# A change to a kernel

A Trainium2 kernel in Tile. Each change is traced through the code before it is run; then its result is given, and at the end why.

## The inputs

The reference program's inputs, by name, type and shape:

~~~text
L0_attn_a_x: float32 [8, 512, 256]
L0_attn_a_W_q: float32 [256, 256]
L0_attn_a_W_k: float32 [256, 256]
L0_attn_a_W_v: float32 [256, 256]
L0_attn_b_q_w: float32 [16, 64, 256]
L0_attn_b_q_b: float32 [16, 1, 64]
L0_attn_b_k_w: float32 [16, 64, 256]
L0_attn_b_k_b: float32 [16, 1, 64]
L0_attn_b_v_w: float32 [16, 64, 256]
L0_attn_b_v_b: float32 [16, 1, 64]
L0_attn_b_l_w: float32 [256, 1024]
L0_attn_b_l_b: float32 [1, 256]
L0_ffn_W_r: float32 [256, 256]
L0_ffn_W_k: float32 [256, 256]
L0_ffn_W_v: float32 [256, 256]
L0_ffn_mu_r: float32 [256]
L0_ffn_mu_k: float32 [256]
~~~

## The kernel

This version passes the check below.

~~~python
from contextlib import ExitStack
import concourse.bass as bass
import concourse.tile as tile
from concourse import mybir
from concourse._compat import with_exitstack
from concourse.masks import make_identity
F32 = mybir.dt.float32
AF = mybir.ActivationFunctionType
ALU = mybir.AluOpType
AX = mybir.AxisListType
P = 128
B, S, D = 8, 512, 256
H, HD = 16, 64
NT = S // P
KC = D // P
NP = H // 2
LN_EPS = 1e-5
NORM_EPS = 1e-12
@with_exitstack
def kernel_body(ctx: ExitStack, tc: tile.TileContext, a: dict, out: bass.AP):
    nc = tc.nc
    const = ctx.enter_context(tc.tile_pool(name="const", bufs=1))
    res = ctx.enter_context(tc.tile_pool(name="res", bufs=4))
    one = ctx.enter_context(tc.tile_pool(name="one", bufs=1))
    two = ctx.enter_context(tc.tile_pool(name="two", bufs=2))
    small = ctx.enter_context(tc.tile_pool(name="small", bufs=4))
    vpool = ctx.enter_context(tc.tile_pool(name="vpool", bufs=3))
    epool = ctx.enter_context(tc.tile_pool(name="epool", bufs=6))
    cpool = ctx.enter_context(tc.tile_pool(name="cpool", bufs=9))
    ps_sc = ctx.enter_context(tc.tile_pool(name="ps_sc", bufs=2, space=bass.MemoryType.PSUM))
    ps_cx = ctx.enter_context(tc.tile_pool(name="ps_cx", bufs=1, space=bass.MemoryType.PSUM))
    ps_mm = ctx.enter_context(tc.tile_pool(name="ps_mm", bufs=3, space=bass.MemoryType.PSUM))
    x = {}
    def load_x(b):
        x[b] = res.tile([P, NT, D], F32, tag="x", name=f"x_{b}")
        nc.sync.dma_start(out=x[b], in_=a["x"][b].rearrange("(t p) d -> p t d", p=P))
    def weight(name, shape, queue):
        t = const.tile(shape, F32, tag=name, name=name)
        queue.dma_start(out=t, in_=a[name])
        return t
    load_x(0)
    wkv = weight("wkv", [P, KC, 2 * D], nc.scalar)
    wq = weight("wq", [P, KC, D], nc.sync)
    mu = weight("mu", [P, 2, KC], nc.gpsimd)
    fr = weight("fr", [P, KC, D], nc.scalar)
    fk = weight("fk", [P, KC, D], nc.sync)
    fv = weight("fv", [P, KC, D], nc.scalar)
    qb = weight("qb", [P, NP], nc.gpsimd)
    kb = weight("kb", [P, NP], nc.gpsimd)
    vb = const.tile([P, H * HD], F32, tag="vb", name="vb")
    nc.gpsimd.dma_start(out=vb, in_=a["vb"].partition_broadcast(P))
    lb = const.tile([P, 1, D], F32, tag="lb", name="lb")
    nc.gpsimd.dma_start(out=lb[:, 0, :], in_=a["lb"].partition_broadcast(P))
    av = weight("av", [P, KC, H * HD], nc.sync)
    ak = weight("ak", [P, KC, H * HD], nc.scalar)
    aq = weight("aq", [P, KC, H * HD], nc.sync)
    load_x(1)
    al = weight("al", [P, NP, D], nc.scalar)
    ident = const.tile([P, P], F32, tag="ident", name="ident")
    make_identity(nc, ident)
    mean_s = const.tile([P, P], F32, tag="mean_s", name="mean_s")
    nc.gpsimd.memset(mean_s, 1.0 / S)
    neg_half = const.tile([P, 2 * NT], F32, tag="neg_half", name="neg_half")
    nc.gpsimd.memset(neg_half, -0.5)
    qb8 = const.tile([P, NP], F32, tag="qb8", name="qb8")
    nc.vector.tensor_scalar(qb8, qb, HD**-0.5, None, ALU.mult)
    def bank(name):
        return ps_mm.tile([P, 512], F32, tag="mm", name=name)
    def normed_t(src, name, dst, at):
        mv = small.tile([P, NT, 2], F32, tag="mv", name=f"mv_{name}")
        for t in range(NT):
            st = small.tile([P, 6], F32, tag="st", name=f"st_{name}_{t}")
            nc.vector.bn_stats(st, src[:, t, :])
            nc.vector.bn_aggr(mv[:, t, :], st)
        rstd = small.tile([P, NT], F32, tag="rstd", name=f"rstd_{name}")
        nc.gpsimd.tensor_scalar(rstd, mv[:, :, 1], LN_EPS, 1.0, ALU.add, ALU.mult)
        nc.gpsimd.tensor_tensor(rstd, rstd, neg_half[:, :NT], ALU.pow)
        yield
        xn = one.tile([P, NT, D], F32, tag="xn", name=f"xn_{name}")
        for t in range(NT):
            nc.vector.tensor_scalar(
                xn[:, t, :], src[:, t, :], mv[:, t, 0:1], rstd[:, t : t + 1],
                ALU.subtract, ALU.mult,
            )
        yield
        for kc in range(KC):
            ps = bank(f"tr_{name}_{kc}")
            for t in range(NT):
                nc.tensor.transpose(
                    ps[:, t * P : (t + 1) * P], xn[:, t, kc * P : (kc + 1) * P], ident
                )
            if kc % 2 == 0:
                nc.scalar.copy(dst[:, kc, at : at + S], ps)
            else:
                nc.vector.tensor_copy(dst[:, kc, at : at + S], ps)
        yield
    def rows(name, lhs, rhs, tp):
        ps = bank(name)
        for u in range(2):
            t = 2 * tp + u
            n = len(lhs)
            for i in range(n):
                nc.tensor.matmul(
                    ps[:, u * D : (u + 1) * D],
                    lhsT=lhs[i][:, t * P : (t + 1) * P],
                    rhs=rhs[:, i, :],
                    start=(i == 0),
                    stop=(i == n - 1),
                )
        return ps
    def ffn(xb, name):
        xp = one.tile([P, KC, S + 1], F32, tag="xp", name=f"xp_{name}")
        nc.gpsimd.memset(xp[:, :, 0:1], 0.0)
        yield from normed_t(xb, name, xp, 1)
        xr = one.tile([P, KC, S], F32, tag="xr", name=f"xr_{name}")
        xk = one.tile([P, KC, S], F32, tag="xk", name=f"xk_{name}")
        nc.gpsimd.tensor_tensor(xr, xp[:, :, 1 : S + 1], xp[:, :, 0:S], ALU.subtract)
        for i, dst in ((1, xk), (0, xr)):
            for kc in range(KC):
                nc.vector.scalar_tensor_tensor(
                    dst[:, kc, :], xr[:, kc, :], mu[:, i, kc : kc + 1], xp[:, kc, 0:S],
                    ALU.mult, ALU.add,
                )
        yield
        r = two.tile([P, NT, D], F32, tag="er", name=f"r_{name}")
        for tp in range(NT // 2):
            ps = rows(f"r_{name}_{tp}", [xr[:, kc, :] for kc in range(KC)], fr, tp)
            rt = r[:, 2 * tp : 2 * tp + 2, :].rearrange("p t d -> p (t d)")
            nc.scalar.activation(rt, ps, AF.Exp, scale=-1.0)
            nc.gpsimd.tensor_scalar(rt, rt, 1.0, 1.0, ALU.add, ALU.mult)
            nc.vector.reciprocal(rt, rt)
            yield
        ka = two.tile([P, KC, S], F32, tag="ka", name=f"ka_{name}")
        for dc in range(KC):
            ps = bank(f"k_{name}_{dc}")
            for kc in range(KC):
                nc.tensor.matmul(
                    ps, lhsT=fk[:, kc, dc * P : (dc + 1) * P], rhs=xk[:, kc, :],
                    start=(kc == 0), stop=(kc == KC - 1),
                )
            rl = two.tile([P, S], F32, tag="rl", name=f"rl_{name}_{dc}")
            nc.scalar.activation(rl, ps, AF.Relu)
            nc.vector.tensor_mul(ka[:, dc, :], ps, rl)
            yield
        for tp in range(NT // 2):
            ps = rows(f"o_{name}_{tp}", [ka[:, kc, :] for kc in range(KC)], fv, tp)
            rt = r[:, 2 * tp : 2 * tp + 2, :].rearrange("p t d -> p (t d)")
            xt = xb[:, 2 * tp : 2 * tp + 2, :].rearrange("p t d -> p (t d)")
            nc.vector.tensor_mul(rt, ps, rt)
            nc.gpsimd.tensor_tensor(xt, xt, rt, ALU.add)
            yield
    xta, vh = {}, {}
    def front(b):
        xb = x[b]
        xt = two.tile([P, KC, S], F32, tag="xt", name=f"xt_{b}")
        yield from normed_t(xb, f"a{b}", xt, 0)
        ss = small.tile([P, 2, NT], F32, tag="ss", name=f"ss_{b}")
        kv = two.tile([P, NT, D], F32, tag="ka", name=f"kv_{b}")
        qs = two.tile([P, NT, D], F32, tag="er", name=f"qs_{b}")
        for t in range(NT):
            ps = bank(f"kv_{b}_{t}")
            for kc in range(KC):
                nc.tensor.matmul(
                    ps, lhsT=xt[:, kc, t * P : (t + 1) * P], rhs=wkv[:, kc, :],
                    start=(kc == 0), stop=(kc == KC - 1),
                )
            vs = two.tile([P, D], F32, tag="av", name=f"av_{b}_{t}")
            nc.scalar.copy(vs, ps[:, D:])
            sq = two.tile([P, D], F32, tag="sq", name=f"sqk_{b}_{t}")
            nc.scalar.activation(sq, ps[:, :D], AF.Square, accum_out=ss[:, 0, t : t + 1])
            nc.vector.tensor_mul(kv[:, t, :], ps[:, :D], vs)
            yield
        for tp in range(NT // 2):
            ps = rows(f"q_{b}_{tp}", [xt[:, kc, :] for kc in range(KC)], wq, tp)
            for u in range(2):
                t = 2 * tp + u
                sq = two.tile([P, D], F32, tag="sq", name=f"sqq_{b}_{t}")
                nc.scalar.activation(
                    sq, ps[:, u * D : (u + 1) * D], AF.Square, accum_out=ss[:, 1, t : t + 1]
                )
            nc.scalar.copy(qs[:, 2 * tp : 2 * tp + 2, :].rearrange("p t d -> p (t d)"), ps)
            yield
        rn = small.tile([P, 2, NT], F32, tag="rn", name=f"rn_{b}")
        nc.gpsimd.tensor_scalar(rn, ss, NORM_EPS**2, 1.0, ALU.max, ALU.mult)
        rnf = rn.rearrange("p a t -> p (a t)")
        nc.gpsimd.tensor_tensor(rnf, rnf, neg_half, ALU.pow)
        yield
        ps = bank(f"gf_{b}")
        for t in range(NT):
            mk = two.tile([P, P], F32, tag="mk", name=f"mk_{b}_{t}")
            nc.vector.tensor_scalar(mk, mean_s, rn[:, 0, t : t + 1], None, ALU.mult)
            nc.tensor.matmul(
                ps[:, :D], lhsT=mk, rhs=kv[:, t, :], start=(t == 0), stop=(t == NT - 1)
            )
        gf = two.tile([P, D], F32, tag="gf", name=f"gf_{b}")
        nc.scalar.copy(gf, ps[:, :D])
        yield
        for t in range(NT):
            nc.vector.scalar_tensor_tensor(
                qs[:, t, :], qs[:, t, :], rn[:, 1, t : t + 1], gf, ALU.mult, ALU.mult
            )
        nc.gpsimd.tensor_tensor(xb, xb, qs, ALU.add)
        yield
        yield from ffn(xb, f"f{b}")
        xta[b] = two.tile([P, KC, S], F32, tag="xt", name=f"xta_{b}")
        yield from normed_t(xb, f"n{b}", xta[b], 0)
        nc.gpsimd.tensor_tensor(xb, xb, lb.to_broadcast([P, NT, D]), ALU.add)
        for half in range(2):
            v = vpool.tile([P, NT, 512], F32, tag="v", name=f"v_{b}_{half}")
            vh[b, half] = v
            cols = slice(half * 512, half * 512 + 512)
            for t in range(NT):
                ps = bank(f"v_{b}_{half}_{t}")
                for kc in range(KC):
                    nc.tensor.matmul(
                        ps, lhsT=xta[b][:, kc, t * P : (t + 1) * P], rhs=av[:, kc, cols],
                        start=(kc == 0), stop=(kc == KC - 1),
                    )
                nc.vector.tensor_tensor(v[:, t, :], ps, vb[:, cols], ALU.add)
                if t % 2:
                    yield
    ctxt = {}
    def tail(b):
        xb = x[b]
        for tp in range(NT // 2):
            ps = rows(f"y_{b}_{tp}", [ctxt[b, p] for p in range(NP)], al, tp)
            xt = xb[:, 2 * tp : 2 * tp + 2, :].rearrange("p t d -> p (t d)")
            nc.vector.tensor_tensor(xt, ps, xt, ALU.add)
            yield
        yield from ffn(xb, f"g{b}")
        nc.sync.dma_start(out=out[b].rearrange("(t p) d -> p t d", p=P), in_=xb)
    qk, es, sums, vsc, cps = {}, {}, {}, {}, {}
    def project(g):
        b, p = divmod(g, NP)
        cols = slice(p * P, (p + 1) * P)
        kt = two.tile([P, S], F32, tag="kt", name=f"kt_{g}")
        qt = two.tile([P, S], F32, tag="qt", name=f"qt_{g}")
        for w, dst in ((ak, kt), (aq, qt)):
            ps = bank(f"qk_{g}")
            for kc in range(KC):
                nc.tensor.matmul(
                    ps, lhsT=w[:, kc, cols], rhs=xta[b][:, kc, :],
                    start=(kc == 0), stop=(kc == KC - 1),
                )
            if dst is kt:
                nc.vector.tensor_scalar(kt, ps, kb[:, p : p + 1], None, ALU.add)
            else:
                nc.scalar.activation(
                    qt, ps, AF.Identity, bias=qb8[:, p : p + 1], scale=HD**-0.5
                )
            yield
        qk[g] = (kt, qt)
    def scores(g, c):
        kt, qt = qk[g]
        if c == 0:
            sums[g] = small.tile([P, NT, 2], F32, tag="sums", name=f"sums_{g}")
        ps = ps_sc.tile([P, 2, S], F32, tag="sc", name=f"sc_{g}_{c}")
        for j in range(2):
            hs = slice(j * HD, (j + 1) * HD)
            nc.tensor.matmul(
                ps[:, j, :], lhsT=kt[hs, c * P : (c + 1) * P], rhs=qt[hs, :],
                start=True, stop=True,
            )
        nm = small.tile([P, 2], F32, tag="nm", name=f"nm_{g}_{c}")
        nc.vector.tensor_reduce(nm, ps, AX.X, ALU.max, negate=True)
        e = epool.tile([P, 2, S], F32, tag="e", name=f"e_{g}_{c}")
        for j in range(2):
            nc.scalar.activation(
                e[:, j, :], ps[:, j, :], AF.Exp, bias=nm[:, j : j + 1],
                accum_out=sums[g][:, c, j : j + 1],
            )
        es[g, c] = e
    def scale_v(g):
        b, p = divmod(g, NP)
        rs = small.tile([P, NT, 2], F32, tag="rs", name=f"rs_{g}")
        nc.vector.reciprocal(rs, sums[g])
        vs = two.tile([P, NT, 2, HD], F32, tag="vs", name=f"vs_{g}")
        cols = slice((p % 4) * P, (p % 4 + 1) * P)
        nc.gpsimd.tensor_tensor(
            vs,
            vh[b, p // 4][:, :, cols].rearrange("p t (j d) -> p t j d", j=2),
            rs.unsqueeze(3).to_broadcast([P, NT, 2, HD]),
            ALU.mult,
        )
        vsc[g] = vs
    def context(g, c):
        if c == 0:
            cps[g] = ps_cx.tile([P, S], F32, tag="cx", name=f"cx_{g}")
        for j in range(2):
            nc.tensor.matmul(
                cps[g][j * HD : (j + 1) * HD, :], lhsT=vsc[g][:, c, j, :],
                rhs=es[g, c][:, j, :], start=(c == 0), stop=(c == NT - 1),
            )
        if c == NT - 1:
            b, p = divmod(g, NP)
            ctxt[b, p] = cpool.tile([P, S], F32, tag="ctx", name=f"ctx_{g}")
            nc.scalar.copy(ctxt[b, p], cps[g])
    def drain(steps):
        for _ in steps:
            pass
    def background(b):
        if b > 0:
            yield from tail(b - 1)
        if b + 1 < B:
            yield from front(b + 1)
    drain(front(0))
    drain(project(0))
    for c in range(NT):
        scores(0, c)
    drain(project(1))
    scale_v(0)
    STEPS = 41
    SLOTS = 6 * NT
    for b in range(B):
        if b + 2 < B:
            load_x(b + 2)
        fill = background(b)
        done = 0
        for p in range(NP):
            g = b * NP + p
            ahead = project(g + 2) if g + 2 < B * NP else iter(())
            if p == 6:
                drain(fill)
            for c in range(NT):
                if g + 1 < B * NP:
                    scores(g + 1, c)
                context(g, c)
                next(ahead, None)
                while done * SLOTS < STEPS * (p * NT + c + 1):
                    next(fill, None)
                    done += 1
            drain(ahead)
            if g + 1 < B * NP:
                scale_v(g + 1)
        drain(fill)
    drain(tail(B - 1))
def kernel(**inputs):
    import numpy as np
    import concourse.bacc as bacc
    from concourse.bass_utils import run_bass_kernel_spmd
    i = {k: np.asarray(v) for k, v in inputs.items()}
    def chunks(w):
        return np.ascontiguousarray(w.reshape(-1, P, w.shape[1]).transpose(1, 0, 2))
    def per_row(v):
        return np.ascontiguousarray(v.reshape(-1, P).T)
    A, F, T = "L0_attn_a_", "L0_ffn_", "L0_attn_b_"
    heads = {k: i[T + k + "_w"].reshape(H * HD, D).T for k in "qkv"}
    arrays = {
        "x": np.ascontiguousarray(i[A + "x"]),
        "wkv": chunks(np.concatenate([i[A + "W_k"].T, i[A + "W_v"].T], axis=1)),
        "wq": chunks(i[A + "W_q"].T),
        "fr": chunks(i[F + "W_r"].T),
        "fk": chunks(i[F + "W_k"].T),
        "fv": chunks(i[F + "W_v"].T),
        "mu": np.ascontiguousarray(
            np.stack([per_row(i[F + "mu_r"]), per_row(i[F + "mu_k"])], axis=1)
        ),
        "aq": chunks(heads["q"]),
        "ak": chunks(heads["k"]),
        "av": chunks(heads["v"]),
        "qb": per_row(i[T + "q_b"]),
        "kb": per_row(i[T + "k_b"]),
        "vb": np.ascontiguousarray(i[T + "v_b"].reshape(-1)),
        "al": chunks(i[T + "l_w"].T),
        "lb": np.ascontiguousarray(i[T + "l_b"].reshape(-1)),
    }
    nc = bacc.Bacc("TRN2", target_bir_lowering=False, num_devices=1)
    args = {
        k: nc.dram_tensor(f"in_{k}", v.shape, mybir.dt.from_np(v.dtype), kind="ExternalInput").ap()
        for k, v in arrays.items()
    }
    out = nc.dram_tensor("out_0", (B, S, D), F32, kind="ExternalOutput").ap()
    with tile.TileContext(nc) as tc:
        kernel_body(tc, args, out)
    r = run_bass_kernel_spmd(nc, [{f"in_{k}": v for k, v in arrays.items()}], core_ids=[0])
    return r.results[0]["out_0"]
~~~

## The check

Each version is built for the chip and then run in the instruction-level simulator with its race detector on. The run must end, and the outputs must be finite and agree with the reference within bounds. A version can fail by a data race, a semaphore race, a deadlock, NaN or inf, wrong values, a read of memory that it has not written, or a refusal by the build. The simulator fills memory that was never written with NaN and refuses most reads of bytes that still belong to an earlier tile. Tile gives a tile its slot at its first write; tiles of one tag take their slots in the order in which the code first writes them, while other ready work may be reordered; a deadlock over slots is found when the kernel is built.

## Change 1, to the kernel above

~~~diff
--- before.py
+++ after.py
@@ -14,48 +14,102 @@
 NT = S // P
 KC = D // P
 NP = H // 2
+PB = 2 * NP
 LN_EPS = 1e-5
 NORM_EPS = 1e-12
+BANK = 1.72
+ATT = 3.8
+class Steps:
+    def __init__(self, gen, due, now):
+        self.gen, self.due = gen, due
+        self.advance(now)
+    def advance(self, now):
+        step = next(self.gen, None)
+        self.live = step is not None
+        if self.live:
+            self.cost, wait, self.gate = step
+            self.ready = now + wait
+class Order:
+    def __init__(self):
+        self.chains, self.now, self.period = [], 0.0, -1
+    def add(self, gen, due):
+        self.chains.append(Steps(gen, due, self.now))
+    def run(self, c):
+        self.now = max(self.now, c.ready) + c.cost
+        c.advance(self.now)
+        if not c.live:
+            self.chains.remove(c)
+    def able(self):
+        a = [c for c in self.chains if c.ready <= self.now and c.gate <= self.period]
+        return min(a, key=lambda c: c.due) if a else None
+    def fill(self, budget, most=99):
+        start = self.now
+        while most:
+            c = self.able()
+            if c is None or (c.cost and self.now - start + c.cost / 2 > budget):
+                break
+            most -= c.cost > 0
+            self.run(c)
+        return self.now - start
+    def until(self, period):
+        while True:
+            late = [c for c in self.chains if c.due < period]
+            if not late:
+                return
+            c = self.able()
+            if c is None or c not in late:
+                c = min(late, key=lambda c: (c.ready, c.due))
+            self.run(c)
+    def finish(self):
+        self.period = 10**6
+        while self.chains:
+            self.run(self.able() or min(self.chains, key=lambda c: c.ready))
 @with_exitstack
 def kernel_body(ctx: ExitStack, tc: tile.TileContext, a: dict, out: bass.AP):
     nc = tc.nc
     const = ctx.enter_context(tc.tile_pool(name="const", bufs=1))
-    res = ctx.enter_context(tc.tile_pool(name="res", bufs=4))
+    res = ctx.enter_context(tc.tile_pool(name="res", bufs=5))
     one = ctx.enter_context(tc.tile_pool(name="one", bufs=1))
     two = ctx.enter_context(tc.tile_pool(name="two", bufs=2))
     small = ctx.enter_context(tc.tile_pool(name="small", bufs=4))
-    vpool = ctx.enter_context(tc.tile_pool(name="vpool", bufs=3))
     epool = ctx.enter_context(tc.tile_pool(name="epool", bufs=6))
-    cpool = ctx.enter_context(tc.tile_pool(name="cpool", bufs=9))
+    cpool = ctx.enter_context(tc.tile_pool(name="cpool", bufs=8))
     ps_sc = ctx.enter_context(tc.tile_pool(name="ps_sc", bufs=2, space=bass.MemoryType.PSUM))
     ps_cx = ctx.enter_context(tc.tile_pool(name="ps_cx", bufs=1, space=bass.MemoryType.PSUM))
     ps_mm = ctx.enter_context(tc.tile_pool(name="ps_mm", bufs=3, space=bass.MemoryType.PSUM))
+    ctx.enter_context(tc.manual_schedule())
     x = {}
-    def load_x(b):
+    def load_x(b, split=False):
         x[b] = res.tile([P, NT, D], F32, tag="x", name=f"x_{b}")
-        nc.sync.dma_start(out=x[b], in_=a["x"][b].rearrange("(t p) d -> p t d", p=P))
+        rows = a["x"][b].rearrange("(t p) d -> p t d", p=P)
+        if split:
+            for t in range(NT):
+                nc.sync.dma_start(out=x[b][:, t, :], in_=rows[:, t, :])
+        else:
+            nc.sync.dma_start(out=x[b], in_=rows)
     def weight(name, shape, queue):
         t = const.tile(shape, F32, tag=name, name=name)
         queue.dma_start(out=t, in_=a[name])
         return t
-    load_x(0)
+    load_x(0, split=True)
     wkv = weight("wkv", [P, KC, 2 * D], nc.scalar)
-    wq = weight("wq", [P, KC, D], nc.sync)
+    wq = weight("wq", [P, KC, D], nc.scalar)
     mu = weight("mu", [P, 2, KC], nc.gpsimd)
+    fk = weight("fk", [P, KC, D], nc.sync)
     fr = weight("fr", [P, KC, D], nc.scalar)
-    fk = weight("fk", [P, KC, D], nc.sync)
-    fv = weight("fv", [P, KC, D], nc.scalar)
+    fv = weight("fv", [P, KC, D], nc.sync)
     qb = weight("qb", [P, NP], nc.gpsimd)
     kb = weight("kb", [P, NP], nc.gpsimd)
+    ak = weight("ak", [P, KC, H * HD], nc.scalar)
+    aq = weight("aq", [P, KC, H * HD], nc.sync)
+    load_x(1)
+    av = weight("av", [P, KC, H * HD], nc.scalar)
     vb = const.tile([P, H * HD], F32, tag="vb", name="vb")
     nc.gpsimd.dma_start(out=vb, in_=a["vb"].partition_broadcast(P))
     lb = const.tile([P, 1, D], F32, tag="lb", name="lb")
     nc.gpsimd.dma_start(out=lb[:, 0, :], in_=a["lb"].partition_broadcast(P))
-    av = weight("av", [P, KC, H * HD], nc.sync)
-    ak = weight("ak", [P, KC, H * HD], nc.scalar)
-    aq = weight("aq", [P, KC, H * HD], nc.sync)
-    load_x(1)
-    al = weight("al", [P, NP, D], nc.scalar)
+    al = weight("al", [P, NP, D], nc.sync)
+    load_x(2)
     ident = const.tile([P, P], F32, tag="ident", name="ident")
     make_identity(nc, ident)
     mean_s = const.tile([P, P], F32, tag="mean_s", name="mean_s")
@@ -64,9 +118,11 @@
     nc.gpsimd.memset(neg_half, -0.5)
     qb8 = const.tile([P, NP], F32, tag="qb8", name="qb8")
     nc.vector.tensor_scalar(qb8, qb, HD**-0.5, None, ALU.mult)
+    order = Order()
     def bank(name):
         return ps_mm.tile([P, 512], F32, tag="mm", name=name)
-    def normed_t(src, name, dst, at):
+    def normed_t(src, name, dst, at, wait):
+        yield 0, wait, 0
         mv = small.tile([P, NT, 2], F32, tag="mv", name=f"mv_{name}")
         for t in range(NT):
             st = small.tile([P, 6], F32, tag="st", name=f"st_{name}_{t}")
@@ -75,14 +131,14 @@
         rstd = small.tile([P, NT], F32, tag="rstd", name=f"rstd_{name}")
         nc.gpsimd.tensor_scalar(rstd, mv[:, :, 1], LN_EPS, 1.0, ALU.add, ALU.mult)
         nc.gpsimd.tensor_tensor(rstd, rstd, neg_half[:, :NT], ALU.pow)
-        yield
+        yield 0, 4.6, 0
         xn = one.tile([P, NT, D], F32, tag="xn", name=f"xn_{name}")
         for t in range(NT):
             nc.vector.tensor_scalar(
                 xn[:, t, :], src[:, t, :], mv[:, t, 0:1], rstd[:, t : t + 1],
                 ALU.subtract, ALU.mult,
             )
-        yield
+        yield 1.1, 2.0, 0
         for kc in range(KC):
             ps = bank(f"tr_{name}_{kc}")
             for t in range(NT):
@@ -93,45 +149,42 @@
                 nc.scalar.copy(dst[:, kc, at : at + S], ps)
             else:
                 nc.vector.tensor_copy(dst[:, kc, at : at + S], ps)
-        yield
     def rows(name, lhs, rhs, tp):
         ps = bank(name)
+        n = len(lhs)
         for u in range(2):
             t = 2 * tp + u
-            n = len(lhs)
             for i in range(n):
                 nc.tensor.matmul(
                     ps[:, u * D : (u + 1) * D],
                     lhsT=lhs[i][:, t * P : (t + 1) * P],
-                    rhs=rhs[:, i, :],
+                    rhs=rhs[i],
                     start=(i == 0),
                     stop=(i == n - 1),
                 )
         return ps
-    def ffn(xb, name):
+    def chunks_of(w):
+        return [w[:, kc, :] for kc in range(KC)]
+    def ffn(xb, name, wait):
         xp = one.tile([P, KC, S + 1], F32, tag="xp", name=f"xp_{name}")
         nc.gpsimd.memset(xp[:, :, 0:1], 0.0)
-        yield from normed_t(xb, name, xp, 1)
-        xr = one.tile([P, KC, S], F32, tag="xr", name=f"xr_{name}")
+        yield from normed_t(xb, name, xp, 1, wait)
+        xr = two.tile([P, KC, S], F32, tag="xr", name=f"xr_{name}")
         xk = one.tile([P, KC, S], F32, tag="xk", name=f"xk_{name}")
-        nc.gpsimd.tensor_tensor(xr, xp[:, :, 1 : S + 1], xp[:, :, 0:S], ALU.subtract)
+        for kc in range(KC):
+            nc.gpsimd.tensor_tensor(
+                xr[:, kc, :], xp[:, kc, 1 : S + 1], xp[:, kc, 0:S], ALU.subtract
+            )
+        yield 0, 2.2, 0
         for i, dst in ((1, xk), (0, xr)):
             for kc in range(KC):
                 nc.vector.scalar_tensor_tensor(
                     dst[:, kc, :], xr[:, kc, :], mu[:, i, kc : kc + 1], xp[:, kc, 0:S],
                     ALU.mult, ALU.add,
                 )
-        yield
-        r = two.tile([P, NT, D], F32, tag="er", name=f"r_{name}")
-        for tp in range(NT // 2):
-            ps = rows(f"r_{name}_{tp}", [xr[:, kc, :] for kc in range(KC)], fr, tp)
-            rt = r[:, 2 * tp : 2 * tp + 2, :].rearrange("p t d -> p (t d)")
-            nc.scalar.activation(rt, ps, AF.Exp, scale=-1.0)
-            nc.gpsimd.tensor_scalar(rt, rt, 1.0, 1.0, ALU.add, ALU.mult)
-            nc.vector.reciprocal(rt, rt)
-            yield
         ka = two.tile([P, KC, S], F32, tag="ka", name=f"ka_{name}")
         for dc in range(KC):
+            yield BANK, 1.9 * (dc == 0), 0
             ps = bank(f"k_{name}_{dc}")
             for kc in range(KC):
                 nc.tensor.matmul(
@@ -140,24 +193,30 @@
                 )
             rl = two.tile([P, S], F32, tag="rl", name=f"rl_{name}_{dc}")
             nc.scalar.activation(rl, ps, AF.Relu)
-            nc.vector.tensor_mul(ka[:, dc, :], ps, rl)
-            yield
+            nc.vector.scalar_tensor_tensor(ka[:, dc, :], ps, 0.5, rl, ALU.mult, ALU.mult)
+        r = two.tile([P, NT, D], F32, tag="r", name=f"r_{name}")
         for tp in range(NT // 2):
-            ps = rows(f"o_{name}_{tp}", [ka[:, kc, :] for kc in range(KC)], fv, tp)
+            yield BANK, 0, 0
+            ps = rows(f"r_{name}_{tp}", chunks_of(xr), chunks_of(fr), tp)
+            rt = r[:, 2 * tp : 2 * tp + 2, :].rearrange("p t d -> p (t d)")
+            nc.scalar.activation(rt, ps, AF.Tanh, scale=0.5)
+        for tp in range(NT // 2):
+            yield BANK, 0, 0
+            ps = rows(f"o_{name}_{tp}", chunks_of(ka), chunks_of(fv), tp)
             rt = r[:, 2 * tp : 2 * tp + 2, :].rearrange("p t d -> p (t d)")
             xt = xb[:, 2 * tp : 2 * tp + 2, :].rearrange("p t d -> p (t d)")
-            nc.vector.tensor_mul(rt, ps, rt)
+            nc.vector.scalar_tensor_tensor(rt, rt, 1.0, ps, ALU.add, ALU.mult)
             nc.gpsimd.tensor_tensor(xt, xt, rt, ALU.add)
-            yield
     xta, vh = {}, {}
     def front(b):
         xb = x[b]
-        xt = two.tile([P, KC, S], F32, tag="xt", name=f"xt_{b}")
-        yield from normed_t(xb, f"a{b}", xt, 0)
+        xt = one.tile([P, KC, S], F32, tag="xt", name=f"xt_{b}")
+        yield from normed_t(xb, f"a{b}", xt, 0, 0)
         ss = small.tile([P, 2, NT], F32, tag="ss", name=f"ss_{b}")
-        kv = two.tile([P, NT, D], F32, tag="ka", name=f"kv_{b}")
-        qs = two.tile([P, NT, D], F32, tag="er", name=f"qs_{b}")
+        kv = one.tile([P, NT, D], F32, tag="kv", name=f"kv_{b}")
+        qs = one.tile([P, NT, D], F32, tag="qs", name=f"qs_{b}")
         for t in range(NT):
+            yield BANK, 1.2 * (t == 0), 0
             ps = bank(f"kv_{b}_{t}")
             for kc in range(KC):
                 nc.tensor.matmul(
@@ -169,9 +228,9 @@
             sq = two.tile([P, D], F32, tag="sq", name=f"sqk_{b}_{t}")
             nc.scalar.activation(sq, ps[:, :D], AF.Square, accum_out=ss[:, 0, t : t + 1])
             nc.vector.tensor_mul(kv[:, t, :], ps[:, :D], vs)
-            yield
         for tp in range(NT // 2):
-            ps = rows(f"q_{b}_{tp}", [xt[:, kc, :] for kc in range(KC)], wq, tp)
+            yield BANK, 0, 0
+            ps = rows(f"q_{b}_{tp}", chunks_of(xt), chunks_of(wq), tp)
             for u in range(2):
                 t = 2 * tp + u
                 sq = two.tile([P, D], F32, tag="sq", name=f"sqq_{b}_{t}")
@@ -179,79 +238,86 @@
                     sq, ps[:, u * D : (u + 1) * D], AF.Square, accum_out=ss[:, 1, t : t + 1]
                 )
             nc.scalar.copy(qs[:, 2 * tp : 2 * tp + 2, :].rearrange("p t d -> p (t d)"), ps)
-            yield
         rn = small.tile([P, 2, NT], F32, tag="rn", name=f"rn_{b}")
         nc.gpsimd.tensor_scalar(rn, ss, NORM_EPS**2, 1.0, ALU.max, ALU.mult)
         rnf = rn.rearrange("p a t -> p (a t)")
         nc.gpsimd.tensor_tensor(rnf, rnf, neg_half, ALU.pow)
-        yield
+        yield 0, 5.0, 0
+        nc.vector.tensor_scalar(kv[:, 0, :], kv[:, 0, :], rn[:, 0, 0:1], None, ALU.mult)
+        for t in range(1, NT):
+            nc.vector.scalar_tensor_tensor(
+                kv[:, 0, :], kv[:, t, :], rn[:, 0, t : t + 1], kv[:, 0, :], ALU.mult, ALU.add
+            )
+        yield 0.43, 2.2, 0
         ps = bank(f"gf_{b}")
-        for t in range(NT):
-            mk = two.tile([P, P], F32, tag="mk", name=f"mk_{b}_{t}")
-            nc.vector.tensor_scalar(mk, mean_s, rn[:, 0, t : t + 1], None, ALU.mult)
-            nc.tensor.matmul(
-                ps[:, :D], lhsT=mk, rhs=kv[:, t, :], start=(t == 0), stop=(t == NT - 1)
-            )
+        nc.tensor.matmul(ps[:, :D], lhsT=mean_s, rhs=kv[:, 0, :], start=True, stop=True)
         gf = two.tile([P, D], F32, tag="gf", name=f"gf_{b}")
         nc.scalar.copy(gf, ps[:, :D])
-        yield
+        yield 0, 1.0, 0
         for t in range(NT):
             nc.vector.scalar_tensor_tensor(
                 qs[:, t, :], qs[:, t, :], rn[:, 1, t : t + 1], gf, ALU.mult, ALU.mult
             )
-        nc.gpsimd.tensor_tensor(xb, xb, qs, ALU.add)
-        yield
-        yield from ffn(xb, f"f{b}")
-        xta[b] = two.tile([P, KC, S], F32, tag="xt", name=f"xta_{b}")
-        yield from normed_t(xb, f"n{b}", xta[b], 0)
+        for tp in range(NT // 2):
+            nc.gpsimd.tensor_tensor(
+                xb[:, 2 * tp : 2 * tp + 2, :], xb[:, 2 * tp : 2 * tp + 2, :],
+                qs[:, 2 * tp : 2 * tp + 2, :], ALU.add,
+            )
+        yield from ffn(xb, f"f{b}", 4.5)
+        xta[b] = two.tile([P, KC, S], F32, tag="xta", name=f"xta_{b}")
+        gen = normed_t(xb, f"n{b}", xta[b], 0, 3.0)
+        for i, (cost, wait, _) in enumerate(gen):
+            yield cost, wait, PB * (b - 1) - 2 if i == 2 else 0
         nc.gpsimd.tensor_tensor(xb, xb, lb.to_broadcast([P, NT, D]), ALU.add)
-        for half in range(2):
-            v = vpool.tile([P, NT, 512], F32, tag="v", name=f"v_{b}_{half}")
-            vh[b, half] = v
-            cols = slice(half * 512, half * 512 + 512)
-            for t in range(NT):
-                ps = bank(f"v_{b}_{half}_{t}")
-                for kc in range(KC):
-                    nc.tensor.matmul(
-                        ps, lhsT=xta[b][:, kc, t * P : (t + 1) * P], rhs=av[:, kc, cols],
-                        start=(kc == 0), stop=(kc == KC - 1),
-                    )
-                nc.vector.tensor_tensor(v[:, t, :], ps, vb[:, cols], ALU.add)
-                if t % 2:
-                    yield
+        order.add(values(b, 0), PB * b)
+        order.add(values(b, 1), PB * b + 7)
+    def values(b, half):
+        cols = slice(half * 512, half * 512 + 512)
+        for t in range(NT):
+            yield BANK, 1.5 * (t == 0), PB * (b - 1) + 8 + 8 * half
+            if t == 0:
+                vh[b, half] = one.tile([P, NT, 512], F32, tag=f"v{half}", name=f"v_{b}_{half}")
+            ps = bank(f"v_{b}_{half}_{t}")
+            for kc in range(KC):
+                nc.tensor.matmul(
+                    ps, lhsT=xta[b][:, kc, t * P : (t + 1) * P], rhs=av[:, kc, cols],
+                    start=(kc == 0), stop=(kc == KC - 1),
+                )
+            nc.vector.tensor_tensor(vh[b, half][:, t, :], ps, vb[:, cols], ALU.add)
     ctxt = {}
     def tail(b):
         xb = x[b]
-        for tp in range(NT // 2):
-            ps = rows(f"y_{b}_{tp}", [ctxt[b, p] for p in range(NP)], al, tp)
-            xt = xb[:, 2 * tp : 2 * tp + 2, :].rearrange("p t d -> p (t d)")
-            nc.vector.tensor_tensor(xt, ps, xt, ALU.add)
-            yield
-        yield from ffn(xb, f"g{b}")
+        for half in range(2):
+            pairs = range(half * NP // 2, (half + 1) * NP // 2)
+            for tp in range(NT // 2):
+                yield 2 * BANK, 1.0, PB * b + 10 + 8 * half
+                ps = rows(
+                    f"y_{b}_{half}_{tp}", [ctxt[b, p] for p in pairs],
+                    [al[:, p, :] for p in pairs], tp,
+                )
+                xt = xb[:, 2 * tp : 2 * tp + 2, :].rearrange("p t d -> p (t d)")
+                nc.vector.tensor_tensor(xt, ps, xt, ALU.add)
+        yield from ffn(xb, f"g{b}", 1.5)
         nc.sync.dma_start(out=out[b].rearrange("(t p) d -> p t d", p=P), in_=xb)
     qk, es, sums, vsc, cps = {}, {}, {}, {}, {}
-    def project(g):
+    def project(g, which):
         b, p = divmod(g, NP)
-        cols = slice(p * P, (p + 1) * P)
-        kt = two.tile([P, S], F32, tag="kt", name=f"kt_{g}")
-        qt = two.tile([P, S], F32, tag="qt", name=f"qt_{g}")
-        for w, dst in ((ak, kt), (aq, qt)):
-            ps = bank(f"qk_{g}")
-            for kc in range(KC):
-                nc.tensor.matmul(
-                    ps, lhsT=w[:, kc, cols], rhs=xta[b][:, kc, :],
-                    start=(kc == 0), stop=(kc == KC - 1),
-                )
-            if dst is kt:
-                nc.vector.tensor_scalar(kt, ps, kb[:, p : p + 1], None, ALU.add)
-            else:
-                nc.scalar.activation(
-                    qt, ps, AF.Identity, bias=qb8[:, p : p + 1], scale=HD**-0.5
-                )
-            yield
-        qk[g] = (kt, qt)
+        w, dst = ((ak, "kt"), (aq, "qt"))[which]
+        dst = two.tile([P, S], F32, tag=dst, name=f"{dst}_{g}")
+        ps = bank(f"qk_{g}_{which}")
+        for kc in range(KC):
+            nc.tensor.matmul(
+                ps, lhsT=w[:, kc, p * P : (p + 1) * P], rhs=xta[b][:, kc, :],
+                start=(kc == 0), stop=(kc == KC - 1),
+            )
+        if which == 0:
+            nc.vector.tensor_scalar(dst, ps, kb[:, p : p + 1], None, ALU.add)
+        else:
+            nc.scalar.activation(dst, ps, AF.Identity, bias=qb8[:, p : p + 1], scale=HD**-0.5)
+        qk[g, which] = dst
+        order.now += BANK
     def scores(g, c):
-        kt, qt = qk[g]
+        kt, qt = qk[g, 0], qk[g, 1]
         if c == 0:
             sums[g] = small.tile([P, NT, 2], F32, tag="sums", name=f"sums_{g}")
         ps = ps_sc.tile([P, 2, S], F32, tag="sc", name=f"sc_{g}_{c}")
@@ -295,45 +361,42 @@
             b, p = divmod(g, NP)
             ctxt[b, p] = cpool.tile([P, S], F32, tag="ctx", name=f"ctx_{g}")
             nc.scalar.copy(ctxt[b, p], cps[g])
-    def drain(steps):
-        for _ in steps:
-            pass
-    def background(b):
-        if b > 0:
-            yield from tail(b - 1)
-        if b + 1 < B:
-            yield from front(b + 1)
-    drain(front(0))
-    drain(project(0))
-    for c in range(NT):
-        scores(0, c)
-    drain(project(1))
-    scale_v(0)
-    STEPS = 41
-    SLOTS = 6 * NT
-    for b in range(B):
-        if b + 2 < B:
-            load_x(b + 2)
-        fill = background(b)
-        done = 0
-        for p in range(NP):
-            g = b * NP + p
-            ahead = project(g + 2) if g + 2 < B * NP else iter(())
-            if p == 6:
-                drain(fill)
-            for c in range(NT):
-                if g + 1 < B * NP:
-                    scores(g + 1, c)
-                context(g, c)
-                next(ahead, None)
-                while done * SLOTS < STEPS * (p * NT + c + 1):
-                    next(fill, None)
-                    done += 1
-            drain(ahead)
-            if g + 1 < B * NP:
-                scale_v(g + 1)
-        drain(fill)
-    drain(tail(B - 1))
+    N = B * PB
+    order.add(front(0), -1)
+    order.until(0)
+    project(0, 0)
+    project(0, 1)
+    FRONT = 1.1 * 3 + BANK * 20 + 0.43
+    TAIL = 8 * BANK + 1.1 + 6 * BANK
+    left = (B - 1) * FRONT + 8 * BANK + (B - 1) * TAIL - 4 * BANK
+    for s in range(N + 2):
+        order.period = s
+        b, i = divmod(s, PB)
+        g, half = divmod(s, 2)
+        if i == 0:
+            if b + 3 < B:
+                load_x(b + 3)
+            if b + 1 < B:
+                order.add(front(b + 1), PB * (b + 1) - 3)
+        if i == 10 and b < B:
+            order.add(tail(b), PB * (b + 2) + 4)
+        order.until(s)
+        if s < N:
+            for c in (2 * half, 2 * half + 1):
+                scores(g, c)
+        if s >= 2:
+            for c in (2 * half, 2 * half + 1):
+                context(g - 1, c)
+        order.now += ATT
+        if s < N and g + 1 < B * NP:
+            project(g + 1, half)
+        budget = left / max(N - s, 1)
+        done = order.fill(budget, most=1)
+        if half and s < N:
+            scale_v(g)
+        done += order.fill(budget - done)
+        left -= done
+    order.finish()
 def kernel(**inputs):
     import numpy as np
     import concourse.bacc as bacc
~~~

### Trace

1. Hunks, in order.
- `Steps`/`Order`: a Python model that picks the emission order by due, ready and gate.
- Pools: `res` 4→5, `vpool` removed, `cpool` 9→8, `manual_schedule()` entered.
- Loads: x_0 split into four DMAs, weight queues and order moved, `load_x(2)` early.
- `normed_t`, `ffn`: yields become (cost, wait, gate); `xr` moves to `two`; the sigmoid becomes Tanh with 0.5 factors; tag `er` splits into `r` and `qs`.
- `front`: `xt`, `kv`, `qs` in `one`; the mean uses one matmul; `xta` gets its own tag.
- `values`: tags v0 and v1, one slot each.
- `tail`: two halves of four pairs, then ffn.
- `project` per operand; the main loop runs periods s=0..129.

2. Space. const 51360; res 20480; one 5·4096+4128+16384=40992; two 2·27648=55296; small 1024; epool 24576; cpool 16384. The sum is 210112 against the about 208 KiB that the Trainium skill's SBUF page leaves on trn2, so about 2,700 bytes remain. PSUM is 4+1+3=8 banks.

3. Is the arithmetic kept? `0.5*ps*relu` times `(tanh(z/2)+1)` equals relu²·sigmoid, since sigmoid is (tanh(z/2)+1)/2. Summing kv·rn over t and then multiplying by `mean_s` is the same sum. `scalar_tensor_tensor` gets one PSUM tensor input in each new use. The values hold.

4. Names and v slots. `values(b,0)` is due at 16b, so `until(16b+1)` completes it before `scale_v(8b)` in that period. v0's last read is p=3 at s=16b+7 and the next batch's gate is 16b+8. For v1 the read is at 16b+15 and the gate at 16b+16. xta[b]'s last projection is at 16b+13, before front(b+2) even exists. These are closed by the gates.

5. ctx slots. `cpool` has 8 slots and a batch makes 8 tiles, so ctx of pair (b+1,0), copied in `context(...,3)` at s=16b+19, takes the slot of (b,0). The readers of (b,0) are both `y_{b}_0_*` steps of `tail(b)`. Their gate is 16b+10, but the tail's due is 16b+36, which is forced only at 16b+37. Nothing closes this except the model's own choices, so the schedule has to be run by hand.

6. Budget. FRONT=38.13 and TAIL=25.18, so left≈450.05 and the budget is 3.52 per period, two BANK steps. A period adds 3.8+1.72 to `now` before the fill.
- s=0..2: values(0,*), with two steps forced at s=1.
- s=2..9: front(1) goes from its statistics to gf, often idle on waits.
- s=10, 11: front(1) is waiting, so `tail(0)` emits y_0_0_0 and y_0_0_1. ctx (1,0) at s=19 is safe.
- s=14: front(1) is forced to its end; s=14..17 emit values(1,*).

7. Batch 1.
- s=18: y_0_1_0. s=19: transposes of front(2), then y_0_1_1, which also enters ffn(g0).
- s=20..22: kv and q of front(2), then the tail(0) statistics. s=23: kv scaling, and xn of tail(0).
- s=24: gf costs 0.43, then the tail(0) transposes cost 1.1. By then front(2)'s wait of 1.0 has passed, and its qs step enters ffn.
- s=25: zero-cost steps. s=26: tail(1) is added with due 52; tail(0), due 36, takes k0 and k1.
- s=27: front(2) transposes, then r0 and r1 of tail(0), within a budget of 3.79.
- s=28, 29: front(2) takes k0, k1, r0, r1. s=30: `until(30)` forces the rest of front(2).

8. From there, s=30 and s=31 go to values(2,0), due 32. At s=32 the smallest due among the able chains is tail(0), 36, so it emits o0 and o1. s=33 and s=34 go to values(2,1), due 39. After two BANK steps a y step fails `self.now - start + c.cost / 2 > budget` (in the second fill 1.72+1.72 against about 2.1). So tail(1) has emitted neither of its half-0 steps when s=35 begins.

9. Consequence at s=35. `context(16,3)` allocates the ctx tile of (2,0), and `nc.scalar.copy(ctxt[b, p], cps[g])` is its first write. All eight slots hold batch 1. The slot of (1,0) is freed only after y_1_0_0 and y_1_0_1. Fill at s=35 can emit one y step (the next has a wait of 1.0 and costs 3.44), so the second comes no earlier than the fill of s=36.
On TensorE the s=36 calls `context(17, 0)` come first. Those need the single `cx` bank, which that ScalarE copy has to release. The copy waits for y_1_0_1, y_1_0_1 stands behind context(17,0), and context(17,0) waits for the copy. This is a cycle.

10. Could reordering avoid it? The body now enters `tc.manual_schedule()`, whose definition is not printed; its name and the hand-made emission order point to engines keeping code order. If so, the TensorE queue holds the cycle. The old code emitted all y steps first in `background` and had nine slots, which together covered this.

11. A second place of the same kind is `xp`, with one slot. Entering `ffn` issues `nc.gpsimd.memset(xp[:, :, 0:1], 0.0)` at once, before the norm, while two ffn chains interleave. At s=24 xp of f2 is first written before the s=25 Vector reads of g0's xp. There the GpSimd subtract of g0 is already emitted, so only a cross-engine delay results. Had the memset come between another chain's memset and its subtract, GpSimd would wait on itself; no gate prevents this.

12. Remaining places. Rotation of x over five slots: load_x(b+3) at 16b reuses the slot of b-2, whose tail was due 16b+4, so its store may be emitted after the load. The load's wait then falls on a later store on the same sync queue, again a slot hazard. In batch 2 this concerns load_x(5) at s=32 against tail(0)'s store: `until` has not forced it, and o1 and the store are emitted in that period's fill, after the load. The load on the sync queue would wait for a release that stands behind it on that queue.

13. Weighing. Numerics, space and v slots hold. The slot order does not: load_x(5) at s=32 precedes the store that frees x_0, and ctx (2,0) at s=35 precedes y_1_0_1. Both are fixed by the emitted order and not by timing on the chip, and the builder meets slot cycles before any run. A deadlock found at build is the forecast; the doubt is the unseen `manual_schedule` and the hand-run model.

Verdict before the run: it deadlocks (chance of passing: 17 in 100).

### Result

The version deadlocked.

~~~text
DeadlockException: Deadlock detected!
Tile x_5_1932 (needed by I-1933, InstDMACopy from kernel.py::89) is waiting for a slot of tag 'x' of pool 'res' (bufs=5); all of that tag's slots are held by x_0_87, x_1_112, x_2_122, x_3_369, x_4_1119.
Tile ctx_16_2088 (needed by I-2089, InstTensorCopy from kernel.py::363) is waiting for a slot of tag 'ctx' of pool 'cpool' (bufs=8); all of that tag's slots are held by ctx_10_1489, ctx_11_1584, ctx_12_1681, ctx_13_1785, ctx_14_1913, ctx_15_1997, ctx_8_1275, ctx_9_1376.
If the tiles on a line above must be live at the same time, raise bufs= for their tag or give some of them another tag.
  line 436, in kernel: with tile.TileContext(nc) as tc:
~~~

## Trying a fix

Steps 9 and 12 found both lines: `ctx_16_2088` wants a slot before y_1_0_1 frees ctx_8, and `x_5_1932` precedes the store releasing x_0. Deadlines must order readers before writers. Step 11's unguarded interleaving of `xp`, and likewise `xn` and `xk`, needs an owner.

~~~diff
--- before.py
+++ after.py
@@ -33,11 +33,18 @@
     def __init__(self):
         self.chains, self.now, self.period = [], 0.0, -1
+        self.owner = self.cur = None
     def add(self, gen, due):
         self.chains.append(Steps(gen, due, self.now))
     def run(self, c):
         self.now = max(self.now, c.ready) + c.cost
+        self.cur = c
         c.advance(self.now)
         if not c.live:
             self.chains.remove(c)
+    def claim(self):
+        me = self.cur
+        while self.owner is not None:
+            self.run(self.owner)
+        self.owner = me
     def able(self):
         a = [c for c in self.chains if c.ready <= self.now and c.gate <= self.period]
@@ -133,4 +140,5 @@
         nc.gpsimd.tensor_tensor(rstd, rstd, neg_half[:, :NT], ALU.pow)
         yield 0, 4.6, 0
+        order.claim()
         xn = one.tile([P, NT, D], F32, tag="xn", name=f"xn_{name}")
         for t in range(NT):
@@ -168,6 +176,6 @@
     def ffn(xb, name, wait):
         xp = one.tile([P, KC, S + 1], F32, tag="xp", name=f"xp_{name}")
+        yield from normed_t(xb, name, xp, 1, wait)
         nc.gpsimd.memset(xp[:, :, 0:1], 0.0)
-        yield from normed_t(xb, name, xp, 1, wait)
         xr = two.tile([P, KC, S], F32, tag="xr", name=f"xr_{name}")
         xk = one.tile([P, KC, S], F32, tag="xk", name=f"xk_{name}")
@@ -195,4 +203,5 @@
             nc.scalar.activation(rl, ps, AF.Relu)
             nc.vector.scalar_tensor_tensor(ka[:, dc, :], ps, 0.5, rl, ALU.mult, ALU.mult)
+        order.owner = None
         r = two.tile([P, NT, D], F32, tag="r", name=f"r_{name}")
         for tp in range(NT // 2):
@@ -213,4 +222,5 @@
         xt = one.tile([P, KC, S], F32, tag="xt", name=f"xt_{b}")
         yield from normed_t(xb, f"a{b}", xt, 0, 0)
+        order.owner = None
         ss = small.tile([P, 2, NT], F32, tag="ss", name=f"ss_{b}")
         kv = one.tile([P, NT, D], F32, tag="kv", name=f"kv_{b}")
@@ -269,4 +279,5 @@
         for i, (cost, wait, _) in enumerate(gen):
             yield cost, wait, PB * (b - 1) - 2 if i == 2 else 0
+        order.owner = None
         nc.gpsimd.tensor_tensor(xb, xb, lb.to_broadcast([P, NT, D]), ALU.add)
         order.add(values(b, 0), PB * b)
@@ -286,16 +297,21 @@
             nc.vector.tensor_tensor(vh[b, half][:, t, :], ps, vb[:, cols], ALU.add)
     ctxt = {}
-    def tail(b):
+    def tail(b, half):
         xb = x[b]
-        for half in range(2):
-            pairs = range(half * NP // 2, (half + 1) * NP // 2)
-            for tp in range(NT // 2):
-                yield 2 * BANK, 1.0, PB * b + 10 + 8 * half
-                ps = rows(
-                    f"y_{b}_{half}_{tp}", [ctxt[b, p] for p in pairs],
-                    [al[:, p, :] for p in pairs], tp,
-                )
-                xt = xb[:, 2 * tp : 2 * tp + 2, :].rearrange("p t d -> p (t d)")
-                nc.vector.tensor_tensor(xt, ps, xt, ALU.add)
+        pairs = range(half * NP // 2, (half + 1) * NP // 2)
+        for tp in range(NT // 2):
+            yield 2 * BANK, 1.0, PB * b + 10 + 8 * half
+            ps = rows(
+                f"y_{b}_{half}_{tp}", [ctxt[b, p] for p in pairs],
+                [al[:, p, :] for p in pairs], tp,
+            )
+            xt = xb[:, 2 * tp : 2 * tp + 2, :].rearrange("p t d -> p (t d)")
+            nc.vector.tensor_tensor(xt, ps, xt, ALU.add)
+        if half == 0:
+            order.add(tail(b, 1), PB * b + 26)
+        else:
+            order.add(close(b), PB * (b + 2) + 1)
+    def close(b):
+        xb = x[b]
         yield from ffn(xb, f"g{b}", 1.5)
         nc.sync.dma_start(out=out[b].rearrange("(t p) d -> p t d", p=P), in_=xb)
@@ -375,11 +391,11 @@
         g, half = divmod(s, 2)
         if i == 0:
-            if b + 3 < B:
-                load_x(b + 3)
             if b + 1 < B:
                 order.add(front(b + 1), PB * (b + 1) - 3)
         if i == 10 and b < B:
-            order.add(tail(b), PB * (b + 2) + 4)
+            order.add(tail(b, 0), PB * b + 18)
         order.until(s)
+        if i == 2 and b + 3 < B:
+            load_x(b + 3)
         if s < N:
             for c in (2 * half, 2 * half + 1):
~~~

y half 0 is forced by period 16b+19 and half 1 by 16b+27, before the ctx writes that reuse their slots. The closing ffn and its store are forced by 16b+34, where `load_x` now follows. The owner keeps `xn`, `xp` and `xk` sections apart, and at most two ffns overlap. No tile is added, so space holds. The remaining risk is an uncounted slot order, or a numerical or race fault that the build deadlock hid. Chance of passing: 80 in 100.

The patched version passed the check.

The run confirms that the build now finds a slot order and that the values agree; the patched version was not run on a chip. The patch cures the fault for the check. The new deadlines, together with `load_x` moved behind `until`, close both named waits. The owner gives up interleaving of the claimed norm and ffn sections, and no run tested it alone, so its need is unproven. `load_x` could instead follow the store inside `close`, with x_3 and x_4 loaded elsewhere.

## Why change 1 failed

The check supplies the rule: a tile takes its slot at its first write, and slot cycles are found at build. Where engines keep code order, no reader of the old tile may stand behind the write that waits for its slot, either in the same queue or through a chain of waits across queues. Emitting the last reader before that write rules this out; a reader emitted later that does not depend on the write only delays it, as step 11 says of `xp` at s=24. That `manual_schedule()` keeps code order is likely, as its body is not printed. In the first kernel, `background` emitted the y steps first, with nine ctx slots, and drained each tail before the load that reused its x slot.

On a chip. The build stops while the instructions are being ordered, so no program exists and nothing reaches a chip.

The trace in hindsight. The forecast was right. Steps 7 to 9 decided it for ctx and step 12 for x. Two clauses are off without touching the verdict. In step 3 the new `scalar_tensor_tensor` on `kv` has no PSUM input, so the true wording is at most one. In step 9 the first TensorE calls of s=36 are `scores(18, 0)` and `scores(18, 1)`, not `context(17, 0)`. `scores(18, 0)` already waits for `qt_18`, whose ScalarE activation `project(18, 1)` emitted at s=35 behind the waiting copy; the cycle through `cx` stands as well. Recounted, 210112 bytes, left 450.05 and the budgets 3.52 and 3.79 hold. Step 10 rested on the unprinted `manual_schedule`; the result fits its guess that code order is kept. Step 11's self-wait on `xp` was only a possibility: the message does not list xp. The patched version rules it out by moving the memset behind `normed_t`, into one step with the subtract, but its pass does not show that the wait would have occurred.

To carry over. When emission is moved into due-ordered chains under a manual schedule, check for each rotating tag that no reader of the old tile can come to stand, in a queue or through other waits, behind the first write of the tile that reuses its slot. Forcing the last reader out before that write is the simple way. Here `until` forces only chains with `c.due < period`, so a due period that is not earlier than the period of that write leaves the order to the budget.
